# Start-up schedule of a fused attention, layer-norm and sign-FFN kernel: array warm-up, projection staging, and the order of the x, wv and first-score work

A Trainium2 kernel in raw Bass, reviewed for correctness before it was run.

## The reference

~~~python
import numpy as np
import jax
import jax.numpy as jnp
def _softmax(x, axis=-1):
    return jax.nn.softmax(x, axis=axis)
def _gelu(x):
    return jax.nn.gelu(x, approximate=True)
def _silu(x):
    return jax.nn.silu(x)
def _sigmoid(x):
    return jax.nn.sigmoid(x)
def _layernorm(x, axis=-1, eps=1e-05):
    m = jnp.mean(x, axis=axis, keepdims=True)
    v = jnp.var(x, axis=axis, keepdims=True)
    return (x - m) / jnp.sqrt(v + eps)
def _scatter_add(tgt, idx, src, axis=0):
    return tgt.at[idx].add(src)
def _segment_sum(src, seg, n):
    return jax.ops.segment_sum(src, seg, n)
kernel_name = 'mk_seq_postln_d1_jaxref_r4_c802eb'
def setup_inputs(seed: int=0):
    np.random.seed(seed)
    _w = jnp.asarray
    def _L0_attn_setup():
        import jax, jax.numpy as jnp
        import numpy as np
        import math
        D_MODEL = 512
        NUM_HEADS = 16
        HEAD_DIM = D_MODEL // NUM_HEADS
        key = jax.random.key(seed)
        k_x, k_wqkv, k_bqkv, k_wo, k_bo = jax.random.split(key, 5)
        B, S = (2, 512)
        scale = 1.0 / math.sqrt(D_MODEL)
        return {'x': jax.random.normal(k_x, (B, S, D_MODEL), dtype=jnp.float32), 'w_qkv': jax.random.normal(k_wqkv, (3 * D_MODEL, D_MODEL), dtype=jnp.float32) * scale, 'b_qkv': jax.random.normal(k_bqkv, (3 * D_MODEL,), dtype=jnp.float32) * 0.01, 'w_out': jax.random.normal(k_wo, (D_MODEL, D_MODEL), dtype=jnp.float32) * scale, 'b_out': jax.random.normal(k_bo, (D_MODEL,), dtype=jnp.float32) * 0.01}
    _L0_attn_in = _L0_attn_setup()
    def _L0_ffn_setup():
        import jax, jax.numpy as jnp
        import numpy as np
        @jax.custom_vjp
        def ste_sign(x):
            return jnp.sign(x)
        def _ste_fwd(x):
            return (jnp.sign(x), None)
        def _ste_bwd(_, g):
            return (g,)
        ste_sign.defvjp(_ste_fwd, _ste_bwd)
        D_MODEL = 512
        D_HIDDEN = 2048
        key = jax.random.key(seed)
        k_x, k_up, k_dn = jax.random.split(key, 3)
        x = jax.random.normal(k_x, (2, 512, D_MODEL), dtype=jnp.float32)
        up_weight = jax.random.normal(k_up, (D_HIDDEN, D_MODEL), dtype=jnp.float32) * 0.02
        down_weight = jax.random.normal(k_dn, (D_MODEL, D_HIDDEN), dtype=jnp.float32) * 0.02
        up_scale = jnp.ones((D_HIDDEN,), dtype=jnp.float32)
        down_scale = jnp.ones((D_MODEL,), dtype=jnp.float32)
        output_scale = jnp.ones((1,), dtype=jnp.float32)
        return {'x': x, 'up_weight': up_weight, 'down_weight': down_weight, 'up_scale': up_scale, 'down_scale': down_scale, 'output_scale': output_scale}
    _L0_ffn_in = _L0_ffn_setup()
    _d = {'L0_attn_x': _L0_attn_in['x'], 'L0_attn_w_qkv': _L0_attn_in['w_qkv'], 'L0_attn_b_qkv': _L0_attn_in['b_qkv'], 'L0_attn_w_out': _L0_attn_in['w_out'], 'L0_attn_b_out': _L0_attn_in['b_out'], 'L0_ffn_up_weight': _L0_ffn_in['up_weight'], 'L0_ffn_down_weight': _L0_ffn_in['down_weight'], 'L0_ffn_up_scale': _L0_ffn_in['up_scale'], 'L0_ffn_down_scale': _L0_ffn_in['down_scale'], 'L0_ffn_output_scale': _L0_ffn_in['output_scale']}
    _x0 = _d['L0_attn_x']
    _d['L0_attn_x'] = jax.random.normal(jax.random.fold_in(jax.random.key(seed), 1), (2, 1024, 512), dtype=_x0.dtype)
    del _x0
    return _d
def reference(L0_attn_x, L0_attn_w_qkv, L0_attn_b_qkv, L0_attn_w_out, L0_attn_b_out, L0_ffn_up_weight, L0_ffn_down_weight, L0_ffn_up_scale, L0_ffn_down_scale, L0_ffn_output_scale):
    def _L0_attn_ref(x, w_qkv, b_qkv, w_out, b_out):
        import jax, jax.numpy as jnp
        import numpy as np
        import math
        D_MODEL = 512
        NUM_HEADS = 16
        HEAD_DIM = D_MODEL // NUM_HEADS
        B, S, D = x.shape
        H, Hd = (NUM_HEADS, HEAD_DIM)
        qkv = jnp.einsum('bsd,ed->bse', x, w_qkv) + b_qkv
        qkv = qkv.reshape(B, S, 3, H, Hd)
        q = jnp.transpose(qkv[:, :, 0], (0, 2, 1, 3))
        k = jnp.transpose(qkv[:, :, 1], (0, 2, 1, 3))
        v = jnp.transpose(qkv[:, :, 2], (0, 2, 1, 3))
        scores = jnp.einsum('bhqd,bhkd->bhqk', q, k) / math.sqrt(Hd)
        causal = jnp.triu(jnp.full((S, S), -jnp.inf, dtype=scores.dtype), k=1)
        scores = scores + causal[None, None]
        attn = jax.nn.softmax(scores, axis=-1)
        out = jnp.einsum('bhqk,bhkd->bhqd', attn, v)
        out = jnp.transpose(out, (0, 2, 1, 3)).reshape(B, S, D)
        return jnp.einsum('bsd,ed->bse', out, w_out) + b_out
    def _L0_ffn_ref(x, up_weight, down_weight, up_scale, down_scale, output_scale):
        import jax, jax.numpy as jnp
        import numpy as np
        @jax.custom_vjp
        def ste_sign(x):
            return jnp.sign(x)
        def _ste_fwd(x):
            return (jnp.sign(x), None)
        def _ste_bwd(_, g):
            return (g,)
        ste_sign.defvjp(_ste_fwd, _ste_bwd)
        D_MODEL = 512
        D_HIDDEN = 2048
        up_w = ste_sign(up_weight)
        down_w = ste_sign(down_weight)
        hidden = jnp.einsum('bsd,hd->bsh', x, up_w) * up_scale
        hidden = jax.nn.relu(hidden)
        out = jnp.einsum('bsh,dh->bsd', hidden, down_w) * down_scale
        return out * output_scale
    x = L0_attn_x
    x = _layernorm(x + _L0_attn_ref(x, L0_attn_w_qkv, L0_attn_b_qkv, L0_attn_w_out, L0_attn_b_out), axis=-1)
    x = _layernorm(x + _L0_ffn_ref(x, L0_ffn_up_weight, L0_ffn_down_weight, L0_ffn_up_scale, L0_ffn_down_scale, L0_ffn_output_scale), axis=-1)
    return x
_drawn_inputs = setup_inputs
def setup_inputs(seed=0):
    import zlib
    import numpy as np
    out = dict(_drawn_inputs(seed))
    spreads = {'L0_ffn_up_scale': (1.0, 0.2), 'L0_ffn_down_scale': (1.0, 0.2)}
    factors = {'L0_attn_b_qkv': 6.112, 'L0_attn_b_out': 6.961}
    for name, (base, spread) in spreads.items():
        noise = np.random.default_rng([zlib.crc32(name.encode()), seed]).standard_normal(out[name].shape)
        drawn = base * np.exp(spread * noise) if base else spread * noise
        out[name] = jnp.asarray(drawn.astype(out[name].dtype))
    for name, factor in factors.items():
        out[name] = (out[name] * factor).astype(out[name].dtype)
    return out
~~~

## The kernel before

This version passed the check below.

Parts that the change does not touch are left out, as marked.

~~~python
import numpy as np
import concourse.bass as bass
from concourse import mybir
from contextlib import ExitStack
FP32 = mybir.dt.float32
FP32R = mybir.dt.float32r
BF16 = mybir.dt.bfloat16
ALU = mybir.AluOpType
ACT = mybir.ActivationFunctionType
AXIS_X = mybir.AxisListType.X
P = 128
BATCH, SEQ, D, HEADS, FF = 2, 1024, 512, 16, 2048
HD = D // HEADS
TOKENS = BATCH * SEQ
DC = D // P
GROUPS = D // P
GH = P // HD
HALF = 512
QT = SEQ // P
STEPS = BATCH * GROUPS
SCALE = float(HD) ** -0.5
NEG = -3.0e38
EPS = 1e-5
PIECES = [(f, j, h) for f in range(2) for j in range(4 * (f + 1)) for h in range(GH)]
NP = len(PIECES)
RING = 18
LEAD = 1.6
DIAG = [n for n, (f, j, h) in enumerate(PIECES) if j >= 4 * f]
ND = len(DIAG)
PAIRED = [13, 13, 19.6, 19.6, 28, 28, 36, 36, 44, 44, 52, 52]
PAIRED_COPY = [19.73, 52.08]
ALONE = [[11.2, 13.5, 15.7, 18.3, 28, 30, 32.2, 36, 40.6, 43.3, 46.5, 50.3],
         [10, 12.4, 15, 17.5, 24, 28, 31.5, 35, 38.5, 42.5, 46, 48.6]]
ALONE_COPY = [[19.25, 50.4], [17.6, 48.7]]
MAXIMA = [11.5 + 0.7 * u for u in range(16)] + [23.4 + 0.73 * u for u in range(17)] + [37.5 + 0.66 * u for u in range(15)]
LAST_MAXIMA = ([11.5 + 0.5 * u for u in range(3)] + [13.4 + 0.48 * u for u in range(13)] + [24 + 0.68 * u for u in range(17)]
               + [37.5 + 0.66 * u for u in range(15)])
BATCHES = [(0, STEPS - 2, 0, 2), (STEPS - 2, STEPS - 1, 1, 2), (STEPS - 1, STEPS, 0, 2)]
AT_ONCE = (STEPS - 2, 0)
BLOCK = [(1, 2, 0.5, 0.98, 13.05, 15.8, 18.5), (1, 3, 13.3, 0.5, 19.65, 22.4, 24.8),
         (2, 0, 20.5, 1.2, 34.4, 37.2, 40), (2, 1, 36.3, 0.6, 44.05, 46.8, 49.2)]
LAST_BLOCK = [(1, 2, 4.2, 0.48, 9.9, 12.5, 14.9), (1, 3, 16.5, 0.5, 22.2, 24.8, 27.3)]
FIRST_ADD, LAST_ADD = 4, 8
NA = 3 * GH
UNITS = [(h, i, c) for f in range(2) for c in range(f + 1) for h in range(GH) for i in range(4 * f, 4 * f + 4)]
NU = len(UNITS)
NU0 = 4 * GH
NU1 = 33
NB = 4
PROJ = [(0, 0), (1, 0), (0, 1), (1, 1)]
PARTS = [(0, 0), (1, 0), (0, 1)]
VT = TOKENS // P
VSTAGE = 3
CH = TOKENS // HALF
TT = HALF // P
HM = FF // P
FIRST_UP = NP * STEPS + 0.5
ROUNDS = [(0, (0, 1)), (0, (2, 3))] + [(i, tuple(range(TT))) for i in range(1, CH)]
TILES = [0, 2, 4, 8, 12, 16]
FILL_FROM = 17
JOBS = [("out", 0), ("out", 1), ("up", 0), ("up", 1), ("down", 0), ("up", 2), ("down", 1), ("up", 3), ("down", 2), ("up", 4),
        ("down", 3), ("up", 5), ("down", 4), ("up", 6), ("down", 5), ("up", 7), ("down", 6), ("down", 7)]
def wait(eng, sem, value):
    if value > 0:
        eng.wait_ge(sem, value)
def adds(s):
    return s != STEPS - 2
def adding_steps(s):
    return s - (s > STEPS - 2)
def piece_cols(n):
    f, j, _ = PIECES[n]
    lo = max(HALF * f, P * j)
    return lo, HALF * (f + 1) - lo, lo - HALF * f
def plan():
    todo = []
    def put(slot, what, s=0, n=0):
        todo.append((slot, len(todo), (what, s, n)))
    for n in range(8):
        put(-200, "x", 0, n)
    for c in range(DC):
        put(-200, "w_low", 0, c)
    for k in range(NB):
        for m in range(12):
            put(-190 + 10 * k, "proj", 0, 12 * k + m)
        put(-190 + 10 * k, "full", 0, k)
        put(-190 + 10 * k, "high", 0, k)
        put(-190 + 10 * k, "keep", 0, k)
        if k > 0:
            put(-190 + 10 * k, "stack", 0, k - 1)
        if k == 1:
            for c in range(DC):
                put(-179, "wv", 0, c)
    put(-155, "stack", 0, NB - 1)
    for n in range(8):
        put(-178 if n < DC else -168, "load_x", 1, n)
        put(-136 + 2 * n, "x", 1, n)
    put(-153, "load_w", 1)
    put(-119, "ones", 0)
    lone = 4
    for j in range(VT):
        for q in range(4):
            at = -150 + 4 * j + q
            put(at, "v", j, q)
            if j >= lone:
                u = 4 * (j - lone) + q
                put(at, "max", 0, u)
                if u == NU1 - 1:
                    put(at, "shift", 0, 0)
        put(at, "vout", j)
    for k, at in enumerate((-114, -106)):
        for m in range(12):
            put(at + 0.3 * m, "proj", 1, 12 * k + m)
        put(at + 5, "full", 1, k)
        put(at + 5, "high", 1, k)
        put(at + 6.5, "keep", 1, k)
        put((-104.5, -97)[k], "stack", 1, k)
    put(-104, "v_rows", 0)
    put(-1 - LEAD, "ones", 1)
    put(0.9, "row_max", 0, 1)
    put(1.2, "shift", 0, 1)
    for s in range(STEPS):
        t = NP * s
        for n in range(NP):
            put(t + n - LEAD, "score", s, n)
        paired = s < STEPS - 2
        for g, at in enumerate(PAIRED if paired else ALONE[s % 2]):
            put(t + at, "pv", s, g)
            if g < FIRST_ADD or g >= LAST_ADD or not adds(s):
                put(t + at, "sum", s, g)
        if adds(s):
            for a in range(NA):
                put(t + 21.7 + 1.3 * a, "add", s, a)
# ... lines 133 to 238 left out
def build(nc, x_rows, x_cols, w_qk, w_v, b_qk, b_v, w_out, b_out, up_w, down_w, up_s, down_s, out_s, out):
    top = ExitStack()
    with top:
        def sem(name):
            return top.enter_context(nc.semaphore(name))
        def sb(ctx, name, shape, dt, side=None):
            return ctx.enter_context(nc.sbuf_tensor(name, shape, dt, side=side))
        def pb(name):
            return top.enter_context(nc.psum_tensor(name, [P, HALF], FP32))
        heads_dram = nc.dram_tensor("heads_t", [GROUPS, P, TOKENS], FP32, kind="Internal").ap()
        sums_dram = nc.dram_tensor("sums", [STEPS * 2 * GH * HALF], FP32, kind="Internal").ap()
        inv_dram = nc.dram_tensor("inverses", [STEPS * 2 * GH * HALF], FP32, kind="Internal").ap()
        qk_dram = nc.dram_tensor("qk_parts", [2, NB, P, 2, HALF], FP32, kind="Internal").ap()
        v_dram = nc.dram_tensor("v_all", [GROUPS, BATCH, P, QT, P], FP32, kind="Internal").ap()
# ... lines 253 to 411 left out
            return ps_unit[i] if r == 0 else ps_down[i - 2] if r == 1 else ps_down[i]
        def down_at(m):
            return HM - 2 - m + 2 * (m % 2)
        def hidden(r):
            return (hid0, hid0_raw) if r == 0 else (hid, hid_raw)
        def tokens(r):
            return P * len(ROUNDS[r][1])
        def columns(r):
            tiles = ROUNDS[r][1]
            return slice(tiles[0] * P, (tiles[-1] + 1) * P)
        def proj_bank(s, k):
            return ps_score[0] if s == 0 and k % 2 or s == 1 and k == 0 else ps_proj
        def heads_in(s):
            return heads_raw if s else h1_even
        def scaled(s):
            return DC if s else DC - 1
        def inverses(s):
            return turned[s][0][:, :, :].bitcast(FP32) if s < 2 else spread_sb[:, :, :]
        def sums_at(s):
            return sums_sb[:, :] if s < STEPS - 2 else v_rows[:, 0, 0:4, :].rearrange("p j e -> p (j e)")
        def sums_stored(steps, f):
            return steps - (f == 0 and steps > STEPS - 2)
        def columns_of(k):
            return early_inv[:, :] if k == 0 else late_inv[:, 0:16] if k == 1 else late_inv[:, 16:48]
        def batch(dram, k):
# ... lines 437 to 453 left out
        def _(sp):
            def load_x(b, n):
                c, t0, p, dst = x_piece(b, n)
                if p >= RING:
# ... lines 458 to 469 left out
            for n in range(4):
                sp.wait_ge(s_x[n], 16)
            sp.dma_start(wv_raw[:, :, :], w_v).then_inc(s_wvd, 16)
            sp.dma_start(v_bias, b_v.partition_broadcast(P)).then_inc(s_bv, 16)
            for what, s, n in todo:
                if what == "v_rows":
                    for i in range(VSTAGE):
                        sp.wait_ge(s_vs[i], 16 * len([j for j in range(QT * (s % 2 + 1)) if j % VSTAGE == i]))
                    wait(sp, s_pv, NP * (s - 1))
                    sp.dma_start(v_rows[:, s % 2, :, :], v_dram[s // 2, s % 2]).then_inc(s_vl[s % 2], 16)
                if what == "load_x":
# ... lines 481 to 483 left out
                if what == "keep":
                    k = NB * s + n
                    sp.wait_ge(s_qk, k + 1)
                    sp.wait_ge(s_lo, k + 1)
                    wait(sp, s_stack[n], 48 * (s - 1))
                    sp.dma_start(qk_dram[s % 2, n], parts[:, k % 2, :, :].bitcast(FP32)).then_inc(s_keep[k % 2], 16)
                if what == "stack":
                    k = NB * s + n
                    t, f = PROJ[n]
                    sp.wait_ge(s_keep[k % 2], 16 * (k // 2 + 1))
                    if s == 1 and n == 0:
                        sp.wait_ge(s_wvl, DC)
                    if s == 1 and n > 1:
                        sp.wait_ge(s_vp, VT)
                    wait(sp, s_score, NP * (s - 2) + (16, 32, NP, NP)[n])
                    for quad, part in enumerate(((0, 0, 1), (0, 1, 0))[t]):
# ... lines 500 to 545 left out
                if what == "job":
                    if n == 0:
                        sp.wait_ge(s_proj, NB * STEPS)
                    wait(sp, s_sign, n - 1)
                    if n in (2, 3):
                        sp.wait_ge(s_wol, n - 1)
# ... lines 552 to 557 left out
                if what == "fetch":
                    f, b = s % 2, s // 2
                    sp.wait_ge(s_st[f], 16 * (2 * (scaled(s) - 1) + b + 1))
                    if s == 0:
                        for i in range(VSTAGE):
                            sp.wait_ge(s_vs[i], 16 * len(range(i, VT, VSTAGE)))
                    if s == 1:
                        sp.wait_ge(s_score, NP * (STEPS - 1))
# ... lines 566 to 573 left out
                if what == "fetch_x":
                    for i in range(TT):
                        wait(sp, s_h1, TT * (s - 1) + i + 1)
                        sp.dma_start(x_tile[:, i, :], x_rows[s * HALF + i * P:s * HALF + (i + 1) * P, :]).then_inc(s_xt[i], 16)
                if what == "out":
# ... lines 579 to 584 left out
        def _(pool):
            nc.gpsimd.memset(causal[:, :], 0.0).then_inc(s_const, 1)
            nc.gpsimd.memset(ident[:, :], 0.0).then_inc(s_const, 1)
            nc.gpsimd.memset(ones[:, :], 1.0).then_inc(s_const, 1)
            nc.gpsimd.memset(maxes[:, :, :], NEG).then_inc(s_const, 1)
            nc.gpsimd.memset(eps[:, :], EPS).then_inc(s_const, 1)
            pool.wait_ge(s_const, 5)
            nc.gpsimd.affine_select(out=causal[:, HALF - P:], in_=causal[:, HALF - P:], compare_op=ALU.is_ge, fill=NEG,
                                    base=0, pattern=[[-1, P]], channel_multiplier=1).then_inc(s_const, 1)
            nc.gpsimd.affine_select(out=ident[:, :], in_=ident[:, :], compare_op=ALU.not_equal, fill=1.0, base=0,
                                    pattern=[[-1, P]], channel_multiplier=1).then_inc(s_const, 1)
            for what, s, n in todo:
                if what == "x" and s == 1:
                    c, t0, p, src = x_piece(1, n)
                    pool.wait_ge(s_xh, p + 1)
                    nc.gpsimd.tensor_tensor(xs[1][:, c, t0:t0 + HALF], src, xs[0][:, c, t0:t0 + HALF].bitcast(FP32),
                                            ALU.subtract).then_inc(s_xl[1], 1)
                if what == "w_low":
                    pool.wait_ge(s_wh, s + 1)
                    nc.gpsimd.tensor_tensor(ws[1][:, n, :, :], w_raw[:, n, :, :], ws[0][:, n, :, :].bitcast(FP32),
                                            ALU.subtract).then_inc(s_wl, 1)
                if what == "wv":
                    pool.wait_ge(s_wvh, n + 1)
                    nc.gpsimd.tensor_tensor(wv[1][:, n, :], wv_raw[:, n, :], wv[0][:, n, :].bitcast(FP32),
                                            ALU.subtract).then_inc(s_wvl, 1)
                if what == "ones":
                    pool.wait_ge(s_wl, DC)
                    pool.wait_ge(s_lo, NB + 2 * s)
                    pool.wait_ge(s_xl[1], 8)
                    pool.wait_ge(s_wvl, DC)
                    if s == 1:
                        pool.wait_ge(s_one, 1)
                        pool.wait_ge(s_vp, VT)
                    nc.gpsimd.memset(stack[s][96:98, 0, :, :].bitcast(FP32), 1.0).then_inc(s_one, 1)
                    pool.wait_ge(s_one, s + 1)
                if what == "high":
                    k = NB * s + n
                    pool.wait_ge(s_qk, k + 1)
                    nc.gpsimd.tensor_tensor(parts[:, k % 2, 1, :], qk_full[:, :], parts[:, k % 2, 0, :].bitcast(FP32),
                                            ALU.subtract).then_inc(s_lo, 1)
                if what == "score" and n in DIAG:
                    pool.wait_ge(s_exp, NP * s + n + 1)
                    tile = probs[:, (NP * s + n) % RING, 0:P]
                    nc.gpsimd.affine_select(out=tile, in_=tile, compare_op=ALU.is_ge, fill=0.0, base=0,
                                            pattern=[[1, P]], channel_multiplier=-1).then_inc(s_mask, 1)
                if what == "add":
                    h = n % GH
                    k = NP * s + GH * (FIRST_ADD + 1) + n
                    pool.wait_ge(s_exp, k + 1)
                    if n < GH:
                        wait(pool, s_used, GH * adding_steps(s) - GH + h + 1)
                        other = probs[:, (k - GH) % RING, :]
                    else:
                        pool.wait_ge(s_add, NA * adding_steps(s) + n - GH + 1)
                        other = added[:, h, :]
                    nc.gpsimd.tensor_tensor(added[:, h, :], other, probs[:, k % RING, :], ALU.add).then_inc(s_add, 1)
                if what == "sign" and n < 2:
                    pool.wait_ge(s_sign, n + 1)
                    nc.gpsimd.tensor_tensor(wo[1][:, 2 * n:2 * n + 2, :].rearrange("p c e -> p (c e)"), raw[:, n, :],
                                            wo[0][:, 2 * n:2 * n + 2, :].rearrange("p c e -> p (c e)").bitcast(FP32),
                                            ALU.subtract).then_inc(s_wol, 1)
                if what == "ln2" and s == CH - 1:
                    pool.wait_ge(s_z, TT * s + n + 1)
                    pool.wait_ge(s_h1, TT * s + n + 1)
                    nc.gpsimd.tensor_tensor(z_sb[:, n, :], z_sb[:, n, :], h1[s % 2][:, n, :], ALU.add).then_inc(s_zr, 1)
                if what == "bias":
                    if s == 0 and n == 0:
                        pool.wait_ge(s_c2, 64)
                    pool.wait_ge(s_xt[n], 16 * (s + 1))
                    nc.gpsimd.tensor_tensor(x_tile[:, n, :], x_tile[:, n, :], b_out_sb[:, :],
                                            ALU.add).then_inc(s_xb, 1)
                if what == "up":
                    parts2, full = hidden(s)
                    pool.wait_ge(s_hdh, HM * s + n + 1)
                    hidden_used(pool, HM * s + n - 2)
                    nc.gpsimd.tensor_tensor(parts2[1][:, (HM * s + n) % 3, 0:tokens(s)], full[:, n % 2, 0:tokens(s)],
                                            parts2[0][:, (HM * s + n) % 3, 0:tokens(s)].bitcast(FP32),
                                            ALU.subtract).then_inc(s_hdl, 1)
        @block.scalar
        def _(act):
# ... lines 665 to 667 left out
            for what, s, n in todo:
# ... lines 669 to 672 left out
                if what == "vout":
                    act.wait_ge(s_ve, s + 1)
                    act.dma_start(v_dram[:, s // QT, :, s % QT, :].rearrange("g p e -> p g e"),
                                 v_stage[:, s % VSTAGE, :].rearrange("p (g e) -> p g e", g=GROUPS)).then_inc(s_vs[s % VSTAGE], 16)
                if what == "wv":
                    if n == 0:
                        act.wait_ge(s_wvd, 16)
                    nc.scalar.activation(wv[0][:, n, :], wv_raw[:, n, :], ACT.Copy).then_inc(s_wvh, 1)
                if what == "full":
                    if s == 0 and n == 0:
                        act.wait_ge(s_bias, 16)
                    act.wait_ge(s_proj, NB * s + n + 1)
                    wait(act, s_lo, NB * s + n)
                    nc.scalar.activation(qk_full[:, :], proj_bank(s, n)[:, :], ACT.Identity,
                                         bias=bias_sb[:, s // 2, PROJ[n][0]:PROJ[n][0] + 1])
                if what == "high":
                    k, t = NB * s + n, PROJ[n][0]
                    wait(act, s_keep[k % 2], 16 * (k // 2))
                    nc.scalar.activation(parts[:, k % 2, 0, :], proj_bank(s, n)[:, :],
                                         ACT.Identity, bias=bias_sb[:, s // 2, t:t + 1]).then_inc(s_qk, 1)
                if what == "shift":
                    wait(act, s_md[1 - n], 32 * (s + n))
                    act.wait_ge(s_mt, 2 * s + n + 1)
                    nc.scalar.activation(shift_h[:, :], bank(what, s, n)[0:NU0, 0:P], ACT.Copy,
                                         scale=-1.0).then_inc(s_mh, 1)
                if what == "score":
# ... lines 699 to 703 left out
                    act.wait_ge(s_score, NP * s + n + 1)
                    wait(act, s_pv, NP * s + n - RING + 1)
                    s0, k = (NP * s + n - RING) // NP, (n - RING) % NP - GH * FIRST_ADD
                    if s0 >= 0 and adds(s0) and 0 <= k < GH * (LAST_ADD - FIRST_ADD):
# ... lines 708 to 710 left out
                if what == "sign":
# ... lines 712 to 722 left out
                    if kind == "down":
# ... lines 724 to 727 left out
                        if k == 0:
                            for q in range(NB):
                                act.wait_ge(s_stack[q], 48 * STEPS)
                            act.wait_ge(s_lo, NB * STEPS)
                        nc.scalar.activation(down_sb[:, 14 - 2 * k:16 - 2 * k, :].rearrange("p m e -> p (m e)"),
                                             src, ACT.Sign).then_inc(s_sign, 1)
                if what == "split":
# ... lines 735 to 738 left out
                    if n == 0:
                        wait(act, s_up, HM * s if s > 1 else 0)
                        if s == 0:
                            act.wait_ge(s_proj, NB * STEPS)
                        if s == 1:
                            act.wait_ge(s_score, NP * STEPS)
# ... lines 745 to 756 left out
                if what == "up":
# ... lines 758 to 762 left out
                    act.wait_ge(s_up, HM * s + n + 1)
                    wait(act, s_hdl, HM * s + n - 1)
                    full = hidden(s)[1]
                    nc.scalar.activation(full[:, n % 2, 0:tokens(s)], ps_up[n % 2][:, 0:tokens(s)], ACT.Relu,
# ... lines 767 to 774 left out
        @block.vector
        def _(dve):
            dve.wait_ge(s_wd, 16)
            nc.vector.tensor_copy(ws[0][:, :, :, :], w_raw[:, :, :, :]).then_inc(s_wh, 1)
            bn = 0
            rs = 0
            for what, s, n in todo:
                if what == "x" and s == 0:
                    c, t0, p, src = x_piece(0, n)
                    dve.wait_ge(s_xh, p + 1)
                    nc.vector.tensor_tensor(xs[1][:, c, t0:t0 + HALF], src, xs[0][:, c, t0:t0 + HALF].bitcast(FP32),
                                            ALU.subtract).then_inc(s_xl[0], 1)
                if what == "vout":
                    if s == 0:
                        dve.wait_ge(s_bv, 16)
                    dve.wait_ge(s_vp, s + 1)
                    wait(dve, s_vs[s % VSTAGE], 16 * (s // VSTAGE))
                    nc.vector.tensor_tensor(v_stage[:, s % VSTAGE, :], v_bank[s % 3][:, :], v_bias,
                                            ALU.add).then_inc(s_ve, 1)
                if what == "w_high":
                    dve.wait_ge(s_wd, 16 * (s + 1))
                    dve.wait_ge(s_proj, 2 * NB * s)
                    nc.vector.tensor_copy(ws[0][:, :, :, :], w_raw[:, :, :, :]).then_inc(s_wh, 1)
                if what == "max":
                    if s == 0 and n == 0:
                        dve.wait_ge(s_const, 7)
                    h, i, c = UNITS[n]
                    col = i // 4 * NU0 + h * 4 + i % 4
                    if n == 0 or n == NU0:
                        wait(dve, s_mt, 2 * s + n // NU0 - 1)
                    dve.wait_ge(s_unit, NU * s + n + 1)
                    if c == i // 4:
# ... lines 807 to 813 left out
                if what == "row_max":
                    dve.wait_ge(s_max, NU * (s + 1))
                    wait(dve, s_mt, 2 * s)
                    nc.vector.tensor_tensor(row_max[:, :], maxes[:, 0, NU0:], maxes[:, 1, NU0:], ALU.max).then_inc(s_mc, 1)
                if what == "shift":
                    wait(dve, s_md[1 - n], 32 * (s + n))
                    dve.wait_ge(s_mh, 2 * s + n + 1)
                    nc.vector.scalar_tensor_tensor(out=shift_l[:, :], in0=bank(what, s, n)[0:NU0, 0:P], scalar=-1.0,
                                                   in1=shift_h[:, :].bitcast(FP32), op0=ALU.mult,
                                                   op1=ALU.subtract).then_inc(s_ml, 1)
                if what == "copy":
                    f = n
                    dve.wait_ge(s_pv, NP * s + (NP if f else 4 * GH))
                    wait(dve, s_st[1 - f], 16 * (s + f))
                    if (s, f) == AT_ONCE:
                        nc.vector.reciprocal(heads_sb[:, :], ps_sum[:, :]).then_inc(s_norm, 1)
                        dve.wait_ge(s_norm, 2 * s + f + 1)
                        nc.vector.tensor_tensor(heads_sb[:, :], ps_heads[:, :], heads_sb[:, :], ALU.mult).then_inc(s_hc, 1)
                    else:
                        nc.vector.tensor_copy(heads_sb[:, :], ps_heads[:, :]).then_inc(s_hc, 1)
                        wait(dve, s_sst[1 - f], 16 * sums_stored(s + f, 1 - f))
                        nc.vector.tensor_copy(sums_at(s), ps_sum[:, :]).then_inc(s_norm, 1)
                if what == "invert":
# ... lines 837 to 844 left out
                if what == "split":
                    dve.wait_ge(s_hh, DC * s + n + 1)
                    nc.vector.tensor_tensor(turned[s % 2][1][:, n, :], heads_in(s)[:, n, :],
                                            turned[s % 2][0][:, n, :].bitcast(FP32), ALU.subtract).then_inc(s_hlo, 1)
                if what == "y":
                    if n == 0 and s == 1:
# ... lines 851 to 857 left out
                    dve.wait_ge(s_bn, bn)
                    wait(dve, s_rs, rs)
                    nc.vector.bn_aggr(mom1[:, n, :], stats[:, 0, :]).then_inc(s_mom, 1)
                if what == "std1":
# ... lines 862 to 870 left out
                if what in ("norm1", "ln1"):
                    if s == 0 and n == 0:
                        dve.wait_ge(s_hlo, DC)
                    wait(dve, s_zr, TT * (s - 1))
                    if s == 1 and n == 0:
                        dve.wait_ge(s_pv, NP * STEPS)
                    nc.vector.tensor_scalar(h1[s % 2][:, n, :], x_tile[:, n, :], mom1[:, n, 0:1], rstd1[:, n:n + 1],
                                            ALU.subtract, ALU.mult).then_inc(s_h1, 1)
                if what == "turn":
                    dve.wait_ge(s_th, TT * s + n + 1)
                    nc.vector.tensor_tensor(turned[s % 2][1][:, :, n * P:(n + 1) * P],
                                            turn_bank(s, n)[:, :].rearrange("p (c q) -> p c q", c=DC),
                                            turned[s % 2][0][:, :, n * P:(n + 1) * P].bitcast(FP32),
                                            ALU.subtract).then_inc(s_tl, 1)
                if what == "up":
                    dve.wait_ge(s_hr, HM * s + n + 1)
# ... lines 887 to 889 left out
                if what == "z":
# ... lines 891 to 896 left out
                    dve.wait_ge(s_dt, TT * s + n + 1)
                    wait(dve, s_o, TT * (s - 1) + n + 1)
                    src = down_bank(0 if n < 2 else 1, n) if s == 0 else ps_down[n]
                    nc.vector.tensor_tensor(z_sb[:, n, :], src[:, :], gain[:, :], ALU.mult).then_inc(s_z, 1)
                if what == "ln2":
# ... lines 902 to 905 left out
                    dve.wait_ge(s_zr, TT * s + n + 1)
                    wait(dve, s_mom2, TT * s + n)
                    nc.vector.bn_stats(stats[:, 1, :], z_sb[:, n, :]).then_inc(s_bn, 1)
                    bn += 1
                    dve.wait_ge(s_bn, bn)
                    nc.vector.bn_aggr(mom2[:, n, :], stats[:, 1, :]).then_inc(s_mom2, 1)
                if what == "out":
# ... lines 913 to 917 left out
                    if s == CH - 1:
                        nc.vector.tensor_scalar(off2[:, k], mom2[:, n, 0:1], rstd2[:, k], -1.0,
                                                ALU.mult, ALU.mult).then_inc(s_off, 1)
                        continue
                    wait(dve, s_os[n % 2], 16 * ((TT * s + n) // 2))
                    nc.vector.tensor_scalar(out_sb[:, n % 2, :], z_sb[:, n, :], mom2[:, n, 0:1], rstd2[:, k],
                                            ALU.subtract, ALU.mult).then_inc(s_o, 1)
        @block.tensor
        def _(pe):
            def bank_read(user):
                if user is None:
                    return
                what, s, n = user
                if what == "score":
                    pe.wait_ge(s_exp, NP * s + n + 1)
                if what == "max":
                    pe.wait_ge(s_max, NU * s + n + 1)
                if what == "shift":
                    pe.wait_ge(s_ml, 2 * s + n + 1)
            for what, s, n in todo:
                if what == "proj":
                    k, m = n // 12, n % 12
                    t, f = PROJ[k]
                    (wp, xp), c = PARTS[m // DC if m < DC or s == 0 else 3 - m // DC], m % DC
                    b, g = s % 2, s // 2
                    t0 = b * SEQ + f * HALF
                    if b == 0 and k == 0 and m == 0:
                        pe.wait_ge(s_wh, g + 1)
                    if b == 0 and k == 0 and wp == 1:
                        pe.wait_ge(s_wl, DC * g + c + 1)
                    if s < 2 and t == 0 and m < DC:
                        pe.wait_ge(s_xh, 8 * b + DC * f + c + 1)
                    if s < 2 and t == 0 and xp == 1:
                        pe.wait_ge(s_xl[b], DC * f + c + 1)
                    if m == 0:
                        wait(pe, s_qk, NB * s + k - (s == 0 or s == 1 and k == 1))
                    mm = nc.tensor.matmul(proj_bank(s, k)[:, :], ws[wp][:, c, t, :], xs[xp][:, c, t0:t0 + HALF],
                                          start=(m == 0), stop=(m == 11))
                    if m == 11:
                        mm.then_inc(s_proj, 1)
                if what == "v":
                    j = s
                    b, f = j // QT, j % QT // 4
                    for m in range(3 * n, 3 * n + 3):
                        (wp, xp), c = ((0, 0), (0, 1), (1, 0))[m // DC], m % DC
                        if m == 0:
                            wait(pe, s_ve, j - 2)
                        if j % 4 == 0 and m < DC:
                            pe.wait_ge(s_xh, 8 * b + DC * f + c + 1)
                        if j % 4 == 0 and xp == 1:
                            pe.wait_ge(s_xl[b], DC * f + c + 1)
                        if j == 0 and m < DC:
                            pe.wait_ge(s_wvh, c + 1)
                        if j == 0 and wp == 1:
                            pe.wait_ge(s_wvl, c + 1)
                        mm = nc.tensor.matmul(v_bank[j % 3][:, :], xs[xp][:, c, j * P:(j + 1) * P], wv[wp][:, c, :],
                                              start=(m == 0), stop=(m == 11))
                    if n == 3:
                        mm.then_inc(s_vp, 1)
                if what == "max":
# ... lines 978 to 985 left out
                    nc.tensor.matmul(bank(what, s, n)[:, 0:width], stack[s % 2][0:96, 1, f, h, i % 4 * P:(i % 4 + 1) * P],
                                     stack[s % 2][0:96, 0, c, h, 0:width], start=True, stop=True).then_inc(s_unit, 1)
                if what == "shift":
                    if s == 0 and n == 0:
                        pe.wait_ge(s_const, 7)
                    if n == 0:
                        pe.wait_ge(s_max, NU * s + NU0)
# ... lines 993 to 995 left out
                    nc.tensor.transpose(bank(what, s, n)[0:NU0, 0:P], row_max[:, :] if n else maxes[:, 0, 0:NU0],
                                        ident[:, :]).then_inc(s_mt, 1)
                if what == "score":
                    f, j, h = PIECES[n]
                    lo, width, _ = piece_cols(n)
                    off = P if width == P else 0
                    if n == 0:
                        pe.wait_ge(s_md[0], 32 * (s + 1))
                        if s < 2:
                            pe.wait_ge(s_one, s + 1)
                        if s == 0:
                            pe.wait_ge(s_qk, NB + 1)
                            pe.wait_ge(s_ve, VT)
                    if n == 4 * GH:
                        pe.wait_ge(s_md[1], 32 * (s + 1))
                    if s == STEPS - 1 and users[what, s, n][0] == 5:
                        pe.wait_ge(s_qk, NB * STEPS)
                    bank_read(users[what, s, n][1])
                    nc.tensor.matmul(bank(what, s, n)[:, 0:width + off],
                                     stack[s % 2][0:98, 0, j // 4, h, j % 4 * P:(j % 4 + 1) * P],
                                     stack[s % 2][0:98, 1, f, h, lo - off - HALF * f:lo + width - HALF * f],
                                     start=True, stop=True).then_inc(s_score, 1)
                if what == "sum_added":
                    pe.wait_ge(s_norm, 2 * s + 1)
                    for h in range(GH):
                        rows = slice(h * HD, (h + 1) * HD)
                        pe.wait_ge(s_add, NA * adding_steps(s) + NA - GH + h + 1)
                        nc.tensor.matmul(ps_sum[rows, :], ones[:, :], added[:, h, :], start=True, stop=False,
                                         tile_position=(0, h * HD)).then_inc(s_used, 1)
                if what in ("pv", "sum"):
                    f, j, _ = PIECES[GH * n]
                    _, width, at = piece_cols(GH * n)
                    if what == "pv" and j == 0:
                        wait(pe, s_hc, 2 * s + f)
                        if f == 0:
                            pe.wait_ge(s_vl[s % 2], 16 * (s // 2 + 1))
                    if what == "sum" and j == 0:
                        wait(pe, s_norm, 2 * s + f)
                    for h in range(GH):
                        k = GH * n + h
                        rows = slice(h * HD, (h + 1) * HD)
                        tile = probs[:, (NP * s + k) % RING, 0:width]
                        args = dict(start=(j == 0), stop=(j == 4 * f + 3), tile_position=(0, h * HD))
                        if what == "sum":
                            nc.tensor.matmul(ps_sum[rows, at:at + width], ones[:, :], tile, **args).then_inc(s_pv, 1)
                            continue
                        if k in DIAG:
# ... lines 1043 to 1048 left out
                if what == "attn":
                    i, m = n // 12, n % 12
                    (wp, xp), c = PARTS[m // DC], m % DC
                    if n == 0:
                        pe.wait_ge(s_hlo, DC * (s + 1))
                        if s == 0:
                            pe.wait_ge(s_sign, 2)
                            pe.wait_ge(s_qk, NB * STEPS)
                        if s == 1:
                            pe.wait_ge(s_z, 1)
# ... lines 1059 to 1062 left out
                    if m == 0 and (s > 0 or i == 1):
                        wait(pe, s_y, TT * s + i)
                    mm = nc.tensor.matmul(attn_bank(s, i)[:, :], turned[s % 2][xp][:, c, i * P:(i + 1) * P], wo[wp][:, c, :],
                                          start=(m == 0), stop=(m == 11))
# ... lines 1067 to 1078 left out
                if what == "up":
# ... lines 1080 to 1084 left out
                    if s == 0:
                        pe.wait_ge(s_sign, JOBS.index(("up", n // 2)) + 1)
                    wait(pe, s_hr, HM * s + n - 1)
                    for m in range(2 * DC):
                        mm = nc.tensor.matmul(ps_up[n % 2][:, 0:tokens(s)], up_sb[n // 8][:, n % 8, m % DC, :],
# ... lines 1090 to 1124 left out
def kernel(L0_attn_x, L0_attn_w_qkv, L0_attn_b_qkv, L0_attn_w_out, L0_attn_b_out, L0_ffn_up_weight,
# ... lines 1126 to 1148 left out
    args = [nc.dram_tensor(name, a.shape, FP32, kind="ExternalInput").ap() for name, a in arrays.items()]
    out = nc.dram_tensor("out", (TOKENS, D), FP32, kind="ExternalOutput").ap()
# ... lines 1151 to 1154 left out
~~~

## The change

The change shortens the time before the first attention scores. Fifteen matmuls on zeros keep the tensor engine busy while the inputs load. The odd projections of step 0 stage through `heads_sb`, so that they need not wait for `qk_full`, and the low half of `wv` moves from GpSimd to VectorE. Several start-up items take new slots in `plan()`, and the wait for the last V tile moves from the first score to the first `pv`.

~~~diff
--- before.py
+++ after.py
@@ -54,8 +54,9 @@
 CH = TOKENS // HALF
 TT = HALF // P
 HM = FF // P
 FIRST_UP = NP * STEPS + 0.5
+WARM = 15
 ROUNDS = [(0, (0, 1)), (0, (2, 3))] + [(i, tuple(range(TT))) for i in range(1, CH)]
 TILES = [0, 2, 4, 8, 12, 16]
 FILL_FROM = 17
 JOBS = [("out", 0), ("out", 1), ("up", 0), ("up", 1), ("down", 0), ("up", 2), ("down", 1), ("up", 3), ("down", 2), ("up", 4),
@@ -75,26 +76,23 @@
     todo = []
     def put(slot, what, s=0, n=0):
         todo.append((slot, len(todo), (what, s, n)))
     for n in range(8):
-        put(-200, "x", 0, n)
+        put(-200 if n < 6 else -189, "x", 0, n)
     for c in range(DC):
         put(-200, "w_low", 0, c)
     for k in range(NB):
         for m in range(12):
             put(-190 + 10 * k, "proj", 0, 12 * k + m)
         put(-190 + 10 * k, "full", 0, k)
         put(-190 + 10 * k, "high", 0, k)
-        put(-190 + 10 * k, "keep", 0, k)
-        if k > 0:
-            put(-190 + 10 * k, "stack", 0, k - 1)
-        if k == 1:
-            for c in range(DC):
-                put(-179, "wv", 0, c)
-    put(-155, "stack", 0, NB - 1)
+        put((-190, -180, -169, -160)[k], "keep", 0, k)
+        put((-171, -170, -156, -155)[k], "stack", 0, k)
+    for c in range(DC):
+        put(-179, "wv", 0, c)
     for n in range(8):
-        put(-178 if n < DC else -168, "load_x", 1, n)
-        put(-136 + 2 * n, "x", 1, n)
+        put(-158 if n < DC else -154, "load_x", 1, n)
+        put(-131 + 2 * n if n < DC else -130 + 2 * n, "x", 1, n)
     put(-153, "load_w", 1)
     put(-119, "ones", 0)
     lone = 4
     for j in range(VT):
@@ -115,10 +113,10 @@
         put(at + 6.5, "keep", 1, k)
         put((-104.5, -97)[k], "stack", 1, k)
     put(-104, "v_rows", 0)
     put(-1 - LEAD, "ones", 1)
-    put(0.9, "row_max", 0, 1)
-    put(1.2, "shift", 0, 1)
+    put(2.4, "row_max", 0, 1)
+    put(4.4, "shift", 0, 1)
     for s in range(STEPS):
         t = NP * s
         for n in range(NP):
             put(t + n - LEAD, "score", s, n)
@@ -420,8 +418,10 @@
             tiles = ROUNDS[r][1]
             return slice(tiles[0] * P, (tiles[-1] + 1) * P)
         def proj_bank(s, k):
             return ps_score[0] if s == 0 and k % 2 or s == 1 and k == 0 else ps_proj
+        def full_sb(s, k):
+            return heads_sb if s == 0 and k % 2 else qk_full
         def heads_in(s):
             return heads_raw if s else h1_even
         def scaled(s):
             return DC if s else DC - 1
@@ -602,12 +602,8 @@
                 if what == "w_low":
                     pool.wait_ge(s_wh, s + 1)
                     nc.gpsimd.tensor_tensor(ws[1][:, n, :, :], w_raw[:, n, :, :], ws[0][:, n, :, :].bitcast(FP32),
                                             ALU.subtract).then_inc(s_wl, 1)
-                if what == "wv":
-                    pool.wait_ge(s_wvh, n + 1)
-                    nc.gpsimd.tensor_tensor(wv[1][:, n, :], wv_raw[:, n, :], wv[0][:, n, :].bitcast(FP32),
-                                            ALU.subtract).then_inc(s_wvl, 1)
                 if what == "ones":
                     pool.wait_ge(s_wl, DC)
                     pool.wait_ge(s_lo, NB + 2 * s)
                     pool.wait_ge(s_xl[1], 8)
@@ -619,9 +615,9 @@
                     pool.wait_ge(s_one, s + 1)
                 if what == "high":
                     k = NB * s + n
                     pool.wait_ge(s_qk, k + 1)
-                    nc.gpsimd.tensor_tensor(parts[:, k % 2, 1, :], qk_full[:, :], parts[:, k % 2, 0, :].bitcast(FP32),
+                    nc.gpsimd.tensor_tensor(parts[:, k % 2, 1, :], full_sb(s, n)[:, :], parts[:, k % 2, 0, :].bitcast(FP32),
                                             ALU.subtract).then_inc(s_lo, 1)
                 if what == "score" and n in DIAG:
                     pool.wait_ge(s_exp, NP * s + n + 1)
                     tile = probs[:, (NP * s + n) % RING, 0:P]
@@ -681,10 +677,10 @@
                 if what == "full":
                     if s == 0 and n == 0:
                         act.wait_ge(s_bias, 16)
                     act.wait_ge(s_proj, NB * s + n + 1)
-                    wait(act, s_lo, NB * s + n)
-                    nc.scalar.activation(qk_full[:, :], proj_bank(s, n)[:, :], ACT.Identity,
+                    wait(act, s_lo, NB * s + n - (s == 0))
+                    nc.scalar.activation(full_sb(s, n)[:, :], proj_bank(s, n)[:, :], ACT.Identity,
                                          bias=bias_sb[:, s // 2, PROJ[n][0]:PROJ[n][0] + 1])
                 if what == "high":
                     k, t = NB * s + n, PROJ[n][0]
                     wait(act, s_keep[k % 2], 16 * (k // 2))
@@ -783,8 +779,12 @@
                     c, t0, p, src = x_piece(0, n)
                     dve.wait_ge(s_xh, p + 1)
                     nc.vector.tensor_tensor(xs[1][:, c, t0:t0 + HALF], src, xs[0][:, c, t0:t0 + HALF].bitcast(FP32),
                                             ALU.subtract).then_inc(s_xl[0], 1)
+                if what == "wv":
+                    dve.wait_ge(s_wvh, n + 1)
+                    nc.vector.tensor_tensor(wv[1][:, n, :], wv_raw[:, n, :], wv[0][:, n, :].bitcast(FP32),
+                                            ALU.subtract).then_inc(s_wvl, 1)
                 if what == "vout":
                     if s == 0:
                         dve.wait_ge(s_bv, 16)
                     dve.wait_ge(s_vp, s + 1)
@@ -933,8 +933,11 @@
                 if what == "max":
                     pe.wait_ge(s_max, NU * s + n + 1)
                 if what == "shift":
                     pe.wait_ge(s_ml, 2 * s + n + 1)
+            pe.wait_ge(s_const, 1)
+            for m in range(WARM):
+                nc.tensor.matmul(ps_unit[1][:, 0:HALF - P], causal[:, 0:P], causal[:, 0:HALF - P], start=True, stop=True)
             for what, s, n in todo:
                 if what == "proj":
                     k, m = n // 12, n % 12
                     t, f = PROJ[k]
@@ -1004,9 +1007,9 @@
                         if s < 2:
                             pe.wait_ge(s_one, s + 1)
                         if s == 0:
                             pe.wait_ge(s_qk, NB + 1)
-                            pe.wait_ge(s_ve, VT)
+                            pe.wait_ge(s_ve, VT - 1)
                     if n == 4 * GH:
                         pe.wait_ge(s_md[1], 32 * (s + 1))
                     if s == STEPS - 1 and users[what, s, n][0] == 5:
                         pe.wait_ge(s_qk, NB * STEPS)
@@ -1026,8 +1029,10 @@
                     f, j, _ = PIECES[GH * n]
                     _, width, at = piece_cols(GH * n)
                     if what == "pv" and j == 0:
                         wait(pe, s_hc, 2 * s + f)
+                        if f == 0 and s == 0:
+                            pe.wait_ge(s_ve, VT)
                         if f == 0:
                             pe.wait_ge(s_vl[s % 2], 16 * (s // 2 + 1))
                     if what == "sum" and j == 0:
                         wait(pe, s_norm, 2 * s + f)
~~~

## The check

The check is the build for the chip, then a run in the instruction-level simulator with its race detector on. The run must end, and the outputs must be finite and agree with the reference within bounds. The ways it can end:

A. it passes
B. a data race: two accesses to the same memory (SBUF, PSUM or DRAM) that nothing orders, a PSUM bank conflict among them
C. a semaphore race: a wait that different increments can meet, or an increment or clear that is not ordered with a wait and can change what the wait sees
D. deadlock or hang: instructions wait on each other for ever, whether the build finds the cycle, the simulator stops, or the run times out
E. NaN or inf turns up in an output or on the way
F. wrong values: finite, but they differ from the reference by more than the check allows
G. a read of memory that was never written or still holds another tile's data, or an access out of bounds
H. the build refuses the kernel: no space, an operand or instruction that the hardware rules do not allow, or a check of the builder such as low-precision accumulation
I. the chip stops the program with an error

## The review, before the run

**Order of the start-up items on GpSimd (least trust).** Every engine walks `todo` in slot order. The second batch of x is now placed by `put(-131 + 2 * n if n < DC else -130 + 2 * n, "x", 1, n)`. With DC = 4 the slots for n = 0..7 are -131, -129, -127, -125, -122, -120, -118 and -116. The old formula `-136 + 2 * n` ended at -122.

`put(-119, "ones", 0)` has not moved, so GpSimd now meets "ones" after x pieces 0 to 5 and before pieces 6 and 7.

The "ones" branch executes `pool.wait_ge(s_xl[1], 8)` unconditionally. The only visible increment of `s_xl[1]` is GpSimd's own `ALU.subtract).then_inc(s_xl[1], 1)` under `what == "x" and s == 1`. VectorE's x branch runs only for `s == 0` and increments `s_xl[0]`.

GpSimd therefore stands at a count of 6 and waits for 8. The two missing increments come from instructions behind the wait in its own queue.

The other engines cannot release it:
- The ACT lines for x are omitted, but their role is the rounded copy counted by `s_xh`.
- TensorE stops in "v" at j = 12, where f = 1 and c = 2 ask `s_xl[1]` for DC + 2 + 1 = 7.
- Had it got past that, the first score needs `s_one` >= 1, which is the memset behind the blocked wait.

In the old order all eight pieces preceded -119, so the same wait was harmless.

**Warm-up matmuls.** They wait for `s_const` >= 1, which the first GpSimd memset, that of `causal`, supplies. They read columns 0:384. The later `affine_select` writes only `causal[:, HALF - P:]`, columns 384:512, so the bytes are disjoint. They write `ps_unit[1]` with start=True, nothing reads that result, and later PE writes to the bank follow in program order. Safe.

**`heads_sb` as staging.** ACT writes it for k = 1 and 3, and GpSimd reads it in "high". The new wait `NB * s + n - (s == 0)` asks for `s_lo` >= 1 at k = 2 (`qk_full` read at k = 0) and >= 2 at k = 3 (`heads_sb` read at k = 1). At s = 1, n = 0 it asks for 4. The first "copy" by VectorE comes after scores that need `s_one`, which follows `s_lo` >= NB. Safe, provided `heads_sb` shares no storage in the omitted allocation.

**keep and stack.** SP's order is keep 0, keep 1, stack 0, stack 1, keep 2, keep 3, stack 2, stack 3. Each stack's `s_keep` wait has its keep ahead of it. `parts[:, k % 2]` is rewritten only after `s_keep[k % 2]` reaches 16·(k//2). Safe.

**x pieces 6 and 7 of batch 0 at -189.** They come after proj 0 and before proj 2, the first use of f = 1, and the order of `s_xh` is kept. Safe.

**wv on VectorE.** One engine makes all four `s_wvl` increments, and the waits on `s_wvh` are unchanged. The inputs are full-partition tiles. Safe.

**`s_ve` at VT - 1.** The first score now covers V tiles up to j = 14. Tile 15 sits in `v_bank[0]`, whose reader is covered by the VT wait placed before the first `pv`. This holds if `v_bank[0]` is not a bank that the scores before slot 13 use. That definition is omitted, so it is a small residual race risk. Execution does not reach it with GpSimd blocked.

**Numerics and shapes.** The arithmetic is unchanged. The warm-up operands are a 128-column stationary and a 384-column moving operand, within one PSUM bank.

The self-wait on GpSimd does not depend on timing and comes before any score, so it precedes the residual doubt about `v_bank[0]`.

Chances: A 3%, B 3%, C 1%, D 90%, E 0.5%, F 1%, G 0.5%, H 1%, I 0%.

Forecast: D

## The result

The version deadlocked.

~~~text
DeadlockException: Deadlock detected!
simulate(): machine quiescent with 46 timeline(s) still parked — deadlock:
  core 0 I-105: parked on SemWait { wait: SyncWait { sync_type: semaphore, id: 139, ant_name: Some("qk_low_ready"), wait_mode: sem_ge_imm, wait_value: Some(5), wait_reg: None }, receive_overhead_ns: 0 }
  core 0 I-10796: parked on DeviceAcquire { device: Engine { engine: DVE, component: WAIT_STAGE }, role: OTHER, parts: DeviceParts { mask: 65535, mode: 0 } }
  core 0 I-10797: parked on DeviceAcquire { device: Engine { engine: DVE, component: WAIT_STAGE }, role: OTHER, parts: DeviceParts { mask: 65535, mode: 0 } }
  core 0 I-1956: parked on SemWait { wait: SyncWait { sync_type: semaphore, id: 139, ant_name: Some("qk_low_ready"), wait_mode: sem_ge_imm, wait_value: Some(5), wait_reg: None }, receive_overhead_ns: 8 }
  core 0 I-1958: parked on DeviceAcquire { device: Engine { engine: Activation, component: WAIT_STAGE }, role: OTHER, parts: DeviceParts { mask: 65535, mode: 0 } }
  core 0 I-1960: parked on DeviceAcquire { device: Engine { engine: Activation, component: WAIT_STAGE }, role: OTHER, parts: DeviceParts { mask: 65535, mode: 0 } }
  core 0 I-3941: parked on SemWait { wait: SyncWait { sync_type: semaphore, id: 147, ant_name: Some("unit_scores_ready"), wait_mode: sem_ge_imm, wait_value: Some(35), wait_reg: None }, receive_overhead_ns: 7 }
  core 0 I-3943: parked on DeviceAcquire { device: Engine { engine: DVE, component: WAIT_STAGE }, role: OTHER, parts: DeviceParts { mask: 65535, mode: 0 } }
  core 0 I-3945: parked on DeviceAcquire { device: Engine { engine: DVE, component: WAIT_STAGE }, role: OTHER, parts: DeviceParts { mask: 65535, mode: 0 } }
  core 0 I-5973: parked on DeviceAcquire { device: Engine { engine: PE, component: WAIT_STAGE }, role: OTHER, parts: DeviceParts { mask: 65535, mode: 0 } }
  core 0 I-5973: parked on SemWait { wait: SyncWait { sync_type: semaphore, id: 121, ant_name: Some("x_low_ready_pool"), wait_mode: sem_ge_imm, wait_value: Some(7), wait_reg: None }, receive_overhead_ns: 29 }
  core 0 I-5975: parked on DeviceAcquire { device: Engine { engine: PE, component: WAIT_STAGE }, role: OTHER, parts: DeviceParts { mask: 65535, mode: 0 } }
  core 0 I-5976: parked on DeviceAcquire { device: Engine { engine: PE, component: WAIT_STAGE }, role: OTHER, parts: DeviceParts { mask: 65535, mode: 0 } }
  core 0 I-5978: parked on DeviceAcquire { device: Engine { engine: PE, component: WAIT_STAGE }, role: OTHER, parts: DeviceParts { mask: 65535, mode: 0 } }
[cut]
~~~

## The repair

A later version passed the same check. Against the failing version:

~~~diff
--- before.py
+++ after.py
@@ -87,19 +87,19 @@
         put(-190 + 10 * k, "high", 0, k)
         put((-190, -180, -169, -160)[k], "keep", 0, k)
         put((-171, -170, -156, -155)[k], "stack", 0, k)
     for c in range(DC):
         put(-179, "wv", 0, c)
     for n in range(8):
         put(-158 if n < DC else -154, "load_x", 1, n)
         put(-131 + 2 * n if n < DC else -130 + 2 * n, "x", 1, n)
     put(-153, "load_w", 1)
-    put(-119, "ones", 0)
+    put(-115, "ones", 0)
     lone = 4
     for j in range(VT):
         for q in range(4):
             at = -150 + 4 * j + q
             put(at, "v", j, q)
             if j >= lone:
                 u = 4 * (j - lone) + q
                 put(at, "max", 0, u)
                 if u == NU1 - 1:
~~~

## Why

**The fault.** Two lines of `plan()` no longer agree. The change moved the second batch's x pieces with `put(-131 + 2 * n if n < DC else -130 + 2 * n, "x", 1, n)` and left `put(-119, "ones", 0)` where it was. With DC = 4, pieces 0 to 7 now stand at -131, -129, -127, -125, -122, -120, -118 and -116. Before, `-136 + 2 * n` ended at -122, so all eight came before -119.

**Code order on GpSimd.** Each engine walks `todo` in order of slot. GpSimd now meets x pieces 0 to 5, then "ones", then pieces 6 and 7. The "ones" branch executes `pool.wait_ge(s_xl[1], 8)`. In the lines printed, the only increments of `s_xl[1]` are GpSimd's own subtractions under `what == "x" and s == 1`. The count stands at 6, and the missing two increments are behind the wait in the same queue. GpSimd waits on itself.

**How the message follows.** The semaphore definitions are left out. The names in the message fit `s_xl[1]`, `s_lo` and `s_unit`.
- `x_low_ready_pool` at 7: TensorE reaches "v" for j = 12 at slots -102 to -99. There f = 1, and `DC * f + c + 1` asks for 5 at m = 4, 6 at m = 5 and 7 at m = 6. So m = 6, the first matmul of q = 2, blocks.
- `unit_scores_ready` at 35: VectorE's "max" asks `NU * s + n + 1`, which is 35 at n = 34. That unit is placed at j = 12, q = 2, just after the blocked "v" on TensorE. Unit 33 had arrived, and it stands after m = 5 on TensorE. The count was therefore at least 6, and the wait for 7 shows it was no more.
- `qk_low_ready` at 5, twice: among the printed waits on `s_lo`, two ask for 5. They are "keep" on SP with k = 4, and "full" on ACT with s = 1, n = 1 (4 + 1). Both need GpSimd's "high" for s = 1, n = 0 at slot -109, which is also behind "ones".

ACT's "full" at -101 and SP's "keep" at -107.5 lie past slots -118 and -116. Neither engine, then, was holding back pieces 6 and 7.

**The repair.** Its one line, `put(-115, "ones", 0)`, puts "ones" after piece 7 at -116 and before "high" at -109. The wait for 8 stays, and all eight increments now precede it in GpSimd's own queue. The fault is cured rather than hidden, and the repaired version passed.

The other parts of the change stand as they were in the version that passed: the slots of `load_x` and of batch 0's x pieces, the warm-up matmuls, `heads_sb` as staging, `wv` on VectorE, the "keep" and "stack" slots, `row_max` and "shift", and the `s_ve` waits. They did not cause the deadlock.

**Not settled.** The printed part of the message is cut and does not show GpSimd's own parked wait; that comes from the code. Why "ones" needs all eight x pieces is left open here. Moving pieces 6 and 7 back before -119 should also remove the cycle (not run).

## On a chip

By the code it would hang a chip too: the wait for 8 precedes, in GpSimd's one instruction stream, the only printed instructions that could raise the count from 6 to 8. The Trainium skill's page "Debugging Trainium Hangs" gives an unsatisfiable set of semaphore waits as a cause of kernel hangs. No chip run is shown.

## The review in hindsight

The review was right. The deciding step was to compute the new x slots as numbers and lay them against the unmoved "ones" at -119: "GpSimd therefore stands at a count of 6 and waits for 8." It then checked who increments `s_xl[1]` and found only GpSimd itself. It also foretold where TensorE stops, "DC + 2 + 1 = 7" at j = 12, and the message shows that value.

One real gap remains. The review never mentions the moved `load_x` slots, `put(2.4, "row_max", 0, 1)` or `put(4.4, "shift", 0, 1)`, so part of the change went unchecked. They proved harmless: the repaired version keeps them and passed.

## What to carry to other kernels

When a change moves items in a schedule that every engine walks in order, write out the new slots as numbers, and for each wait list which of its increments now come before it and which after. Begin with waits whose increments all come from the same engine: if one that the wait needs moves behind it, no other engine can release it. In a deadlock report, the values of the parked waits show which counts were not reached, and the waits already passed show which were; together they point to the instruction that never ran.
